# A change to a kernel

A Trainium2 kernel in raw Bass. Each change is traced through the code before it is run; then its result is given, and at the end why.

## The inputs

From the reference program:

~~~python
kernel_name = 'mk_adaln_d1_jaxref_r8_fc2da2'
_drawn_inputs = setup_inputs
def setup_inputs(seed: int=0):
    np.random.seed(seed)
    _w = jnp.asarray
    def _L0_attn_setup():
        import math
        import jax, jax.numpy as jnp
        import numpy as np
        N_HEADS = 16
        LOCAL_HEADS = 8
        GLOBAL_HEADS = N_HEADS - LOCAL_HEADS
        WINDOW = 32
        NEG_INF = -1e+30
        key = jax.random.key(seed)
        ks = jax.random.split(key, 6)
        B, S, E = (1, 512, 128)
        inp = {'hidden_states': jax.random.normal(ks[0], (B, S, E), dtype=jnp.float32), 'Wq': jax.random.normal(ks[1], (E, E), dtype=jnp.float32) * (1.0 / math.sqrt(E)), 'Wk': jax.random.normal(ks[2], (E, E), dtype=jnp.float32) * (1.0 / math.sqrt(E)), 'Wv': jax.random.normal(ks[3], (E, E), dtype=jnp.float32) * (1.0 / math.sqrt(E)), 'Wo': jax.random.normal(ks[4], (E, E), dtype=jnp.float32) * (1.0 / math.sqrt(E)), 'bo': jnp.zeros((E,), dtype=jnp.float32)}
        return inp
    _L0_attn_in = _L0_attn_setup()
    def _L0_ffn_setup():
        import jax, jax.numpy as jnp
        import numpy as np
        E = 16
        H = 128
        F = 256
        TOP_K = 1
        B, S = (2, 128)
        key = jax.random.key(seed)
        ks = jax.random.split(key, 7)
        s = 0.02
        return {'hidden_states': jax.random.normal(ks[0], (B, S, H), jnp.float32), 'w_router': jax.random.normal(ks[1], (E, H), jnp.float32) * s, 'gate_up_proj': jax.random.normal(ks[2], (E, H, 2 * F), jnp.float32) * s, 'down_proj': jax.random.normal(ks[3], (E, F, H), jnp.float32) * s, 'w_gate': jax.random.normal(ks[4], (F, H), jnp.float32) * s, 'w_up': jax.random.normal(ks[5], (F, H), jnp.float32) * s, 'w_down': jax.random.normal(ks[6], (H, F), jnp.float32) * s}
    _L0_ffn_in = _L0_ffn_setup()
    _L0_c = _w((lambda *s: np.random.randn(*s).astype(np.float32) * 0.05)(4, 128))
    _L0_wmod = _w((lambda *s: np.random.randn(*s).astype(np.float32) * 0.05)(128, 6 * 128) * 128 ** (-0.5))
    _d = {'L0_attn_hidden_states': _L0_attn_in['hidden_states'], 'L0_attn_Wq': _L0_attn_in['Wq'], 'L0_attn_Wk': _L0_attn_in['Wk'], 'L0_attn_Wv': _L0_attn_in['Wv'], 'L0_attn_Wo': _L0_attn_in['Wo'], 'L0_attn_bo': _L0_attn_in['bo'], 'L0_ffn_w_router': _L0_ffn_in['w_router'], 'L0_ffn_gate_up_proj': _L0_ffn_in['gate_up_proj'], 'L0_ffn_down_proj': _L0_ffn_in['down_proj'], 'L0_ffn_w_gate': _L0_ffn_in['w_gate'], 'L0_ffn_w_up': _L0_ffn_in['w_up'], 'L0_ffn_w_down': _L0_ffn_in['w_down'], 'L0_c': _L0_c, 'L0_wmod': _L0_wmod}
    _x0 = _d['L0_attn_hidden_states']
    _d['L0_attn_hidden_states'] = jax.random.normal(jax.random.fold_in(jax.random.key(seed), 1), (4, 1024, 128), dtype=_x0.dtype)
    del _x0
    return _d
def setup_inputs(seed=0):
    import zlib
    import numpy as np
    out = dict(_drawn_inputs(seed))
    spreads = {'L0_attn_bo': (0.0, 0.324)}
    factors = {'L0_ffn_w_router': 8.0,
     'L0_ffn_gate_up_proj': 8.0,
     'L0_ffn_down_proj': 8.0,
     'L0_ffn_w_gate': 8.0,
     'L0_ffn_w_up': 8.0,
     'L0_ffn_w_down': 8.0}
    for name, (base, spread) in spreads.items():
        noise = np.random.default_rng([zlib.crc32(name.encode()), seed]).standard_normal(out[name].shape)
        drawn = base * np.exp(spread * noise) if base else spread * noise
        out[name] = jnp.asarray(drawn.astype(out[name].dtype))
    for name, factor in factors.items():
        out[name] = (out[name] * factor).astype(out[name].dtype)
    return out
~~~

## The kernel

This version passes the check below. Parts that the changes do not touch are left out, as marked.

~~~python
from contextlib import ExitStack
import concourse.bass as bass
from concourse import mybir
F32 = mybir.dt.float32
BF16 = mybir.dt.bfloat16
I32 = mybir.dt.int32
ALU = mybir.AluOpType
ACT = mybir.ActivationFunctionType
AX = mybir.AxisListType
P = 128
B, S, E = 4, 1024, 128
TPB = S // P
NT = B * TPB
H, D, WINDOW = 16, 8, 32
# ... lines 15 to 17 left out
NE, F = 16, 256
# ... lines 19 to 23 left out
NU = 2
UNIT = UH * S + TPB * UH * VW
BAND = P + WINDOW
# ... lines 27 to 30 left out
HALF = 512
def adaln_kernel(nc, x, wqT, wkT, wvT, woT, bo, wrT, gate_up, down, wgT, wuT, wdT, cT, wmod, out):
    ctx = ExitStack()
    with ctx:
        def sb(name, shape, dt=F32):
            return ctx.enter_context(nc.sbuf_tensor(name, shape, dt))
        def sem(name):
            return ctx.enter_context(nc.semaphore(name))
        psum = ctx.enter_context(nc.psum_tensor("psum", [P, 8, HALF], F32))
# ... lines 40 to 44 left out
        identb = sb("identb", [P, P], BF16)
        mask_qk = sb("mask_qk", [P, P], BF16)
        mask_kq = sb("mask_kq", [P, P], BF16)
# ... lines 48 to 52 left out
        dense_w = dict(wo=sb("wo", [P, E]), wr=sb("wr", [P, NE]), wg=sb("wg", [P, F]), wu=sb("wu", [P, F]),
                       wd=sb("wd", [P, 2, E]), wo_gated=sb("wo_gated", [P, B, E]),
# ... lines 55 to 59 left out
        setup(nc, sem, psum, work, x, x_sb, wqT, wkT, wvT, bo, bo_sb, cT, wmod, ident, identb, mask_qk, mask_kq,
              mask_lq, mask_lk, mod_cols, mod_rows, q_parts_d, k_parts_d, v_d)
        attention(nc, sem, psum, work, attn_sb, ident, identb, mask_qk, mask_kq, mask_lq, mask_lk, q_parts_d,
                  k_parts_d, v_d, x_sb, bo_sb, mod_rows, dense_w, woT, wrT, wgT, wuT, wdT, sorted_d)
        feed_forward(nc, sem, psum, work, x_sb, attn_sb, ident, mod_cols, mod_rows, dense_w, gate_up, down,
# ... lines 65 to 69 left out
def setup(nc, sem, psum, work, x, x_sb, wqT, wkT, wvT, bo, bo_sb, cT, wmod, ident, identb, mask_qk, mask_kq,
          mask_lq, mask_lk, mod_cols, mod_rows, q_parts_d, k_parts_d, v_d):
    at = [UNIT * NU]
# ... lines 73 to 91 left out
    ones_of = [k_of(work, u) for u in range(NU)]
# ... lines 93 to 106 left out
    def halves(w):
        return [(w * 2 + c, slice(c * HALF, (c + 1) * HALF)) for c in range(2)]
    def over_batches(eng, step):
        with eng.Fori(0, B - 1) as b:
# ... lines 111 to 114 left out
    with nc.Block() as block:
        @block.sync
        def _(sp):
            for s in (*s_stored, s_vstored):
                sp.sem_inc(s, 16)
# ... lines 120 to 125 left out
            with sp.Fori(0, B) as b:
# ... lines 127 to 138 left out
        def _(pool):
# ... lines 140 to 142 left out
            pool.affine_select(out=ident[:, :], in_=ident[:, :], compare_op=ALU.not_equal, fill=1.0, base=0,
                               pattern=[[-1, P]], channel_multiplier=1).then_inc(s_const, 1)
# ... lines 145 to 150 left out
            pool.memset(identb[:, :], 0.0).then_inc(s_zero, 1)
            pool.memset(mask_qk[:, :], 0.0).then_inc(s_zero, 1)
            pool.memset(mask_kq[:, :], 0.0).then_inc(s_zero, 1)
# ... lines 154 to 156 left out
            pool.affine_select(out=identb[:, :], in_=identb[:, :], compare_op=ALU.not_equal, fill=1.0, base=0,
                               pattern=[[-1, P]], channel_multiplier=1).then_inc(s_const, 1)
            pool.affine_select(out=mask_qk[:, :], in_=mask_qk[:, :], compare_op=ALU.is_ge, fill=NEG, base=0,
                               pattern=[[-1, P]], channel_multiplier=1).then_inc(s_const, 1)
            pool.affine_select(out=mask_kq[:, :], in_=mask_kq[:, :], compare_op=ALU.is_ge, fill=NEG, base=0,
                               pattern=[[1, P]], channel_multiplier=-1).then_inc(s_const, 1)
            pool.wait_ge(s_const, 4)
            for j in range(P // WINDOW):
                rows = mask_lq[j * WINDOW:(j + 1) * WINDOW]
                pool.affine_select(out=rows, in_=rows, compare_op=ALU.is_ge, fill=NEG, base=0,
                                   pattern=[[0, TPB], [1, 2 * WINDOW]], channel_multiplier=-1).then_inc(s_const, 1)
                pool.wait_ge(s_const, 5 + 2 * j)
                pool.affine_select(out=rows, in_=rows, compare_op=ALU.is_ge, fill=NEG, base=WINDOW,
                                   pattern=[[0, TPB], [-1, 2 * WINDOW]], channel_multiplier=1).then_inc(s_const, 1)
                pool.wait_ge(s_const, 6 + 2 * j)
            pool.affine_select(out=mask_lk[:, :, :], in_=mask_lk[:, :, :], compare_op=ALU.is_ge, fill=NEG, base=0,
                               pattern=[[0, 2], [1, BAND]], channel_multiplier=-1).then_inc(s_const, 1)
            pool.wait_ge(s_const, 13)
            pool.affine_select(out=mask_lk[:, :, :], in_=mask_lk[:, :, :], compare_op=ALU.is_ge, fill=NEG, base=WINDOW,
                               pattern=[[0, 2], [-1, BAND]], channel_multiplier=1).then_inc(s_const, 1)
            pool.memset(mask_lq[0:WINDOW, 0, 0:WINDOW], NEG).then_inc(s_const, 1)
            pool.wait_ge(s_const, 14)
            with pool.Fori(0, B - 1) as b:
# ... lines 180 to 182 left out
            for u in range(NU):
                pool.memset(ones_of[u][64:96, :], 1.0).then_inc(s_ones, 1)
            pool.wait_ge(s_ones, NU)
            pool.wait_ge(s_bo, 16)
        @block.scalar
        def _(act):
            act.sem_inc(s_v, 2)
# ... lines 190 to 232 left out
        def _(dve):
            dve.sem_inc(s_rest, 4)
# ... lines 235 to 322 left out
                        pe.wait_ge(s_rest, b * 4 + 2 * w + c + 1)
                        pe.matmul(psum[:, 2 + 2 * w + c, :], wt, hT[:, c * HALF:(c + 1) * HALF],
                                  start=True, stop=True).then_inc(s_proj, 1)
                pe.wait_ge(s_v, b * 2 + 2)
                for c in range(2):
                    for t in range(4):
                        mm = pe.matmul(psum[:, 6 + c, t * P:(t + 1) * P], hT[:, (c * 4 + t) * P:(c * 4 + t + 1) * P],
                                       wv_sb, start=True, stop=True)
                    mm.then_inc(s_vproj, 1)
                if follows(b):
                    turn(b + 1)
            over_batches(pe, step)
            pe.wait_ge(s_c, 4)
            pe.wait_ge(s_hT, 2 * B)
            for b in range(B):
                if b > 1:
                    pe.wait_ge(s_rowsb, b - 1)
                pe.matmul(psum[:, b % 2, :], c_bc[:, b, :], wmod_sb[:, 2 * E:6 * E], start=True, stop=True).then_inc(s_rows, 1)
MAX_BANKS = [
    ([(0, 0, 128, 0), (4, 512, 128, 128)], (0, 8, 2)),
    ([(1, 0, 256, 0), (5, 512, 256, 256)], (1, 8, 2)),
    ([(2, 0, 384, 0)], (2, 1, 1)),
    ([(3, 0, 512, 0)], (3, 1, 1)),
    ([(4, 0, 512, 0)], (4, 1, 1)),
    ([(5, 0, 512, 0)], (5, 1, 1)),
    ([(6, 0, 512, 0)], (6, 1, 1)),
    ([(7, 0, 512, 0)], (7, 1, 1)),
    ([(6, 512, 384, 0)], (10, 1, 1)),
    ([(7, 512, 512, 0)], (11, 1, 1)),
# ... lines 352 to 358 stand in the diff
    MAXIMA_L[3:] + [("turn_m", G)]
RING_A = len(FIRST)
RING = RING_A + 1 + 4
def slot_steps(with_next):
    steps = []
    for kb in range(TPB):
        for part in range(4 if kb < 4 else 2):
            steps.append(("score_g", kb, part))
            if part == 1 and kb:
                steps += [("weigh_g", kb - 1, half) for half in range(0 if kb <= 4 else 1, 2)]
    for kt in range(TPB):
        steps.append(("score_l", kt))
        if kt == 0:
            steps += [("weigh_g", TPB - 1, 1), ("out", G)]
        else:
            steps.append(("weigh_l", kt - 1))
        if kt == 2:
            steps += [("turn_o", G, 0), ("turn_o", G, 1)]
    last = [("weigh_l", TPB - 1), ("out", L), ("turn_o", L, 0), ("turn_o", L, 1)]
    if not with_next:
        return steps[:6] + [("turn_m", L)] + steps[6:] + last
    def cost(step):
        if step[0] == "score_g":
            return (S - step[1] * P + P) * (1 if step[1] < 4 else 2)
        if step[0] == "weigh_g":
            return 4 * (HALF if step[2] * 4 + 4 - step[1] > 4 else (step[2] * 4 + 4 - step[1]) * P)
        return {"score_l": 1300, "weigh_l": 1000, "turn_o": 2000, "out": 0}[step[0]]
    ahead = MAXIMA_G[:5] + [("turn_m", L)] + MAXIMA_G[5:]
    spread = steps.index(("score_l", 3))
    each = sum(map(cost, steps[:spread])) / len(ahead)
    mixed, spent = [], 0
    for i, step in enumerate(steps):
        mixed.append(step)
        spent += cost(step)
        while ahead and (spent >= each or i >= spread):
            mixed.append(ahead.pop(0))
            spent -= each
        if step == ("weigh_l", 5):
            mixed.append(("turn_m", G))
    assert not ahead
    return mixed + MAXIMA_L[:1] + last[:2] + MAXIMA_L[1:] + last[2:]
def attention(nc, sem, psum, work, attn_sb, ident, identb, mask_qk, mask_kq, mask_lq, mask_lk, q_parts_d,
              k_parts_d, v_d, x_sb, bo_sb, mod_rows, dense_w, woT, wrT, wgT, wuT, wdT, sorted_d):
    at = [0]
    def part(n, dt=F32):
        a = work[:, at[0]:at[0] + n]
        at[0] += n
        return a
    q_rep, k_rep, v_u = [], [], []
    for u in range(NU):
        q_rep.append(q_of(work, u).rearrange("p (h s) -> p h s", h=UH))
        k_rep.append(k_of(work, u).rearrange("p (h s) -> p h s", h=UH))
        part(UH * S)
        v_u.append(part(TPB * UH * VW).rearrange("p (t h w) -> p t h w", t=TPB, h=UH))
    probs = [part(4 * S).rearrange("p (h s) -> p h s", h=4) for _ in range(2)]
    o_sb = part(S)
    maxima = [part(4 * 12).rearrange("p (h n) -> p h n", h=4) for _ in (G, L)]
    left = [part(4 * TPB).rearrange("p (h t) -> p h t", h=4) for _ in (G, L)]
    m_parts = [part(NPART * 4 * TPB // 2).bitcast(BF16).rearrange("p (i h t) -> p i h t", i=NPART, h=4) for _ in (G, L)]
    zero = part(4 * TPB).rearrange("p (h t) -> p h t", h=4)
    m_rows = [part(P // 2).bitcast(BF16) for _ in (G, L)]
    inv = [part(16).rearrange("p (t h) -> p t h", t=4) for _ in range(2)]
    sign = part(B * E).rearrange("p (b m) -> p b m", b=B)
# ... lines 422 to 427 stand in the diff
    s_weigh = sem("weighed")
    s_out_free = sem("outputs_copied")
    s_max = [sem("global_maxima_ready"), sem("local_maxima_ready")]
    s_pairs = sem("maxima_paired")
    s_zero = sem("zeros_made")
    s_split = sem("maxima_split_steps")
    s_mparts = [sem("global_maxima_split"), sem("local_maxima_split")]
    s_mrows = [sem("global_max_rows_ready"), sem("local_max_rows_ready")]
    s_m = [sem("global_max_rows_in"), sem("local_max_rows_in")]
    s_inv, s_attn = sem("sums_inverted"), sem("attention_written")
    s_dense_w, s_dense_steps, s_blank = sem("dense_weights_in"), sem("dense_weights_gated"), sem("blank_rows_out")
    LOADS = 16 * 9
    ROWS = 16 * NPART
    def over_slots(eng, slot):
        with eng.Fori(0, B - 1) as b:
            for u in range(NU):
                slot(b, u, b * NU + u, True)
        for u in range(NU):
            slot(B - 1, u, (B - 1) * NU + u, u < NU - 1)
    with nc.Block() as block:
        @block.sync
        def _(sp):
            def load(b, u, quad):
                h0, to = 4 * (u + NU * quad), slice(4 * quad, 4 * quad + 4)
                cols = bass.ds(b * S, S)
                def parts(of, i0, i1):
                    return of[h0:h0 + 4, i0:i1, :, cols].rearrange("h i d s -> (i d) h s")
                for r in range(NPART):
                    row = r * NPART * D
                    sp.dma_start(q_rep[u][row:row + NPART * D, to, :], parts(q_parts_d, 0, NPART)).then_inc(s_load[u][quad], 16)
                    cut = row + (NPART - r) * D
                    sp.dma_start(k_rep[u][row:cut, to, :], parts(k_parts_d, r, NPART)).then_inc(s_load[u][quad], 16)
                    if r:
                        sp.dma_start(k_rep[u][cut:row + NPART * D, to, :], parts(k_parts_d, 0, r)).then_inc(s_load[u][quad], 16)
                vals = v_d[bass.ds(b, 1)].rearrange("o p (t h w) -> (o p) t h w", t=TPB, h=H)
                sp.dma_start(v_u[u][:, :, to, :], vals[:, :, h0:h0 + 4, :]).then_inc(s_load[u][quad], 16)
            def rows(u, quad, unit):
                sp.wait_ge(s_mrows[quad], unit + 1)
                for i in range(NPART):
                    sp.dma_start(q_rep[u][KS + i:KS + i + 1, 4 * quad:4 * quad + 4, :],
                                 m_rows[quad][i * 4 * TPB:(i + 1) * 4 * TPB, :]).then_inc(s_m[quad], 16)
            sp.sem_inc(s_m[L], 16)
            load(0, 0, G)
            load(0, 0, L)
            load(0, 1, G)
            rows(0, G, 0)
            load(0, 1, L)
            for name, w in (("wo", woT), ("wr", wrT), ("wg", wgT), ("wu", wuT)):
                sp.dma_start(dense_w[name][:, :], w).then_inc(s_dense_w, 16)
            sp.dma_start(dense_w["wd"][:, :, :], wdT.rearrange("(c p) e -> p c e", p=P)).then_inc(s_dense_w, 16)
            sp.wait_ge(s_zero, 3)
            sp.dma_start(sorted_d[NE * REGION:, :].rearrange("(r p) e -> p r e", p=P),
                         dense_w["blank"][:, NE:2 * NE, :]).then_inc(s_blank, 16)
            def slot(b, u, s, more):
                rows(u, L, s)
                if not isinstance(b, int):
                    sp.wait_ge(s_weigh, s * STEPS + TPB + 2)
                    load(b + 1, u, G)
                if more:
                    rows(1 - u, G, s + 1)
                if not isinstance(b, int):
                    sp.wait_ge(s_weigh, s * STEPS + STEPS + 2)
                    load(b + 1, u, L)
            over_slots(sp, slot)
            sp.wait_ge(s_blank, 16)
            for quad in (G, L):
                sp.wait_ge(s_m[quad], B * NU * ROWS + 16 * quad)
        @block.gpsimd
        def _(pool):
            def split(quad, unit):
                pool.wait_ge(s_max[quad], unit + 1)
                m = maxima[quad][:, :, 0:TPB]
                n = unit * 8 + quad * 4
                pool.tensor_tensor(m_parts[quad][:, 0], zero, m, ALU.subtract).then_inc(s_split, 1)
                pool.wait_ge(s_split, n + 1)
                pool.tensor_tensor(left[quad], m, m_parts[quad][:, 0], ALU.add).then_inc(s_split, 1)
                pool.wait_ge(s_split, n + 2)
                pool.tensor_tensor(m_parts[quad][:, 1], zero, left[quad], ALU.subtract).then_inc(s_split, 1)
                pool.wait_ge(s_split, n + 3)
                pool.tensor_tensor(left[quad], left[quad], m_parts[quad][:, 1], ALU.add).then_inc(s_split, 1)
                pool.wait_ge(s_split, n + 4)
                pool.tensor_tensor(m_parts[quad][:, 2], zero, left[quad], ALU.subtract).then_inc(s_mparts[quad], 1)
            pool.memset(zero, 0.0).then_inc(s_zero, 1)
            pool.memset(dense_w["blank"][:, :, 0:E], 0.0).then_inc(s_zero, 1)
# ... lines 512 to 519 stand in the diff
                                                     (sign, sign, 1.0, ALU.subtract), (size, g, sign, ALU.mult),
                                                     (size, size, 0.25, ALU.max), (g, size, sign, ALU.mult))):
                    if isinstance(b, float):
                        pool.tensor_scalar(out, a, b, None, op).then_inc(s_gates, 1)
                    else:
                        pool.tensor_tensor(out, a, b, op).then_inc(s_gates, 1)
                    pool.wait_ge(s_gates, (0 if j == 0 else 6) + i + 1)
            for b in range(B):
                pool.tensor_tensor(size[:, b, :], mod_rows[:, b, 0, :], bo_sb[:, :], ALU.mult).then_inc(s_gates, 1)
            pool.wait_ge(s_gates, 12 + B)
            for b in range(B):
# ... lines 531 to 545 stand in the diff
            act.sem_inc(s_out_free, 1)
            def slot(b, u, s, more):
                n = r = turned = 0
                for step in slot_steps(more):
                    if step[0] in ("max_g", "max_l", "turn_m", "turn_o"):
                        r += 1
                        turned = r if step[0] == "turn_o" else turned
                    elif step[0] in ("score_g", "score_l"):
                        kt = step[1] + (TPB if step[0] == "score_l" else 0)
                        to = probs[kt % 2]
                        bank = 2 * (n % 2)
                        act.wait_ge(s_score, s * SCORES + n + 1)
                        first = step[0] == "score_l" or step[2] == 0
                        if first:
                            act.wait_ge(s_weigh, s * STEPS + kt + 1)
                        if step[0] == "score_l":
                            dst = to[:, :, 0:BAND].rearrange("p (a c) q -> p a c q", a=2)
                            src = psum[:, bank:bank + 2, 0:2 * BAND].rearrange("p a (c q) -> p a c q", c=2)
                        elif step[1] < 4:
                            cols = S - step[1] * P
                            dst = to[:, step[2], 0:cols]
                            src = psum[:, bank:bank + 2, :].rearrange("p a q -> p (a q)")[:, 0:cols]
                        else:
                            cols = S - step[1] * P
                            dst = to[:, 2 * step[2]:2 * step[2] + 2, 0:cols]
                            src = psum[:, bank:bank + 2, 0:cols]
                        act.activation(dst, src, ACT.Exp).then_inc(s_exp, 1)
                        n += 1
                    elif step[0] == "out":
                        act.wait_ge(s_weigh, s * STEPS + (step[1] + 1) * TPB + 2)
                        act.wait_ge(s_ring, RING_A + s * RING + turned)
                        act.activation(o_sb, psum[:, 6:8, :].rearrange("p a q -> p (a q)"), ACT.Copy).then_inc(s_out_free, 1)
            over_slots(act, slot)
        @block.vector
        def _(dve):
            dve.memset(psum[:, 6:8, :], 0.0).then_inc(s_init, 1)
            dve.sem_inc(s_ring_free, 2)
            def run(step, s, n, pair):
                kind = step[0]
                bank = psum[:, 4 + pair]
                dve.wait_ge(s_ring, n + 1)
                if kind == "max_g":
# ... lines 588 to 590 left out
                    dve.tensor_reduce(maxima[G][:, h, first:first + by * (count - 1) + 1:by],
                                      bank[:, 0:count * cols].rearrange("p (c k) -> p c k", c=count), AX.X,
                                      ALU.max).then_inc(s_ring_free, 1)
                elif kind == "max_l":
                    _, h = step
                    dve.tensor_reduce(maxima[L][:, h, 0:TPB], bank.rearrange("p (t k) -> p t k", t=TPB), AX.X,
                                      ALU.max).then_inc(s_ring_free, 1)
                elif kind == "turn_m":
                    quad = step[1]
                    if s is not None:
                        dve.wait_ge(s_m[quad], (s + 1) * ROWS if quad == G else s * ROWS + 16)
                    dve.tensor_copy(m_rows[quad][0:96, :], bank.bitcast(BF16)[0:96, 0:P]).then_inc(s_mrows[quad], 1)
                    dve.wait_ge(s_mrows[quad], 1 if s is None else s + 2 - quad)
                    dve.sem_inc(s_ring_free, 1)
            def after(step, n):
                if step == ("max_g", 3, len(MAX_BANKS) - 1):
                    dve.wait_ge(s_ring_free, n + 3)
                    m = maxima[G]
                    dve.tensor_tensor(m[:, :, 4:8], m[:, :, 4:8], m[:, :, 8:12], ALU.max).then_inc(s_max[G], 1)
                elif step == ("max_l", 3):
                    dve.wait_ge(s_ring_free, n + 3)
                    dve.sem_inc(s_max[L], 1)
# ... lines 613 to 615 left out
            def slot(b, u, s, more):
                n = 0
                for step in slot_steps(more):
                    if step[0] in ("max_g", "max_l", "turn_m"):
                        run(step, s, RING_A + s * RING + n, (RING_A + n) % 2)
                        after(step, RING_A + s * RING + n)
                        n += 1
                    elif step[0] == "turn_o":
                        _, quad, c = step
                        h0 = 4 * (u + NU * quad)
                        bank = psum[:, 4 + (RING_A + n) % 2].rearrange("p (t h w) -> p t h w", t=4, h=4)
                        k = s * 4 + quad * 2 + c
                        dve.wait_ge(s_ring, RING_A + s * RING + n + 1)
                        dve.reciprocal(inv[c], bank[:, :, :, D]).then_inc(s_inv, 1)
                        dve.wait_ge(s_inv, k + 1)
                        dve.tensor_tensor(
                            attn_sb[:, bass.ds(b * TPB + 4 * c, 4), h0 * D:(h0 + 4) * D].rearrange("p t (h d) -> p t h d", h=4),
                            bank[:, :, :, 0:D], inv[c].unsqueeze(3).broadcast_to([P, 4, 4, D]),
                            ALU.mult).then_inc(s_ring_free, 1)
                        n += 1
            over_slots(dve, slot)
        @block.tensor
        def _(pe):
# ... lines 639 to 641 left out
            def run(step, u, batch, unit, n, pair):
                kind = step[0]
                if step == ("max_g", 0, 0):
                    pe.wait_ge(s_load[u][G], (batch + 1) * LOADS)
                if step == ("max_l", 0):
                    pe.wait_ge(s_load[u][L], (batch + 1) * LOADS)
                if kind == "turn_m":
                    quad = step[1]
                    pe.wait_ge(s_mparts[quad], unit + 1)
                    bank = ring_bank(n, pair)
                    pe.transpose(bank.bitcast(BF16)[0:96, 0:P], m_parts[quad].rearrange("p i h t -> p (i h t)"),
                                 identb[:, :]).then_inc(s_ring, 1)
                    return
                bank = ring_bank(n, pair)
                if kind == "max_g":
                    _, h, i = step
                    for qt, k0, cols, to in MAX_BANKS[i][0]:
                        last = k0 + cols == (qt + 1) * P
                        mm = pe.matmul(bank[:, to:to + cols], q_rep[u][0:KS, h, qt * P:(qt + 1) * P],
                                       k_rep[u][0:KS, h, k0:k0 + cols], start=True, stop=not last)
                        if last:
                            mm = pe.matmul(bank[:, to + cols - P:to + cols], identb[:, :], mask_qk[:, :],
                                           start=False, stop=True)
                else:
                    _, h = step
                    pe.matmul(bank, identb[:, :], mask_lq[:, :, :].rearrange("p t k -> p (t k)"), start=True, stop=False,
                              skip_group_check=True)
                    for t in range(TPB):
                        for j in range(P // WINDOW):
                            q0 = t * P + j * WINDOW
                            k0 = max(q0 - WINDOW, 0)
                            c0 = t * 2 * WINDOW + k0 - (q0 - WINDOW)
                            cols = q0 + WINDOW - k0
                            mm = pe.matmul(bank[j * WINDOW:(j + 1) * WINDOW, c0:c0 + cols],
                                           q_rep[u][0:KS, 4 + h, q0:q0 + WINDOW], k_rep[u][0:KS, 4 + h, k0:k0 + cols],
                                           start=False, stop=True, skip_group_check=True)
                mm.then_inc(s_ring, 1)
            pe.sem_inc(s_weigh, 2)
            pe.wait_ge(s_init, 1)
            for n, step in enumerate(FIRST):
                run(step, 0, 0, 0, n, n % 2)
            def slot(b, u, s, more):
                n = r = 0
                for step in slot_steps(more):
                    kind = step[0]
                    if kind == "score_g":
                        _, kb, i = step
                        if kb == 0 and i == 0:
                            pe.wait_ge(s_m[G], (s + 1) * ROWS)
                        pe.wait_ge(s_exp, s * SCORES + n + 1)
                        cols = S - kb * P
                        for h in ([i] if kb < 4 else [2 * i, 2 * i + 1]):
                            for c0 in range(0, cols, HALF):
                                bank = 2 * (n % 2) + (c0 // HALF if kb < 4 else h % 2)
# ... lines 696 to 704 stand in the diff
                        kt = step[1]
                        if kt == 0:
                            pe.wait_ge(s_m[L], (s + 1) * ROWS + 16)
                        pe.wait_ge(s_exp, s * SCORES + n + 1)
                        w = min(BAND, S - kt * P)
                        for a in range(2):
                            bank = 2 * (n % 2) + a
                            pe.matmul(psum[:, bank, 0:2 * BAND], identb[:, :],
                                      mask_lk[:, :, :].rearrange("p c q -> p (c q)"), start=True, stop=False,
                                      skip_group_check=True)
                            for c in range(2):
                                h = 4 + 2 * a + c
                                mm = pe.matmul(psum[:, bank, c * BAND:c * BAND + w], k_rep[u][0:KM, h, kt * P:(kt + 1) * P],
                                               q_rep[u][0:KM, h, kt * P:kt * P + w], start=False, stop=True,
                                               skip_group_check=True)
                        mm.then_inc(s_score, 1)
                        n += 1
# ... lines 722 to 728 stand in the diff
                        w = (half + 1) * HALF - q0
                        for h in range(4):
                            mm = pe.matmul(psum[32 * h:32 * h + VW, 6 + half, q0 - half * HALF:HALF], v_u[u][:, kb, h, :],
                                           probs[kb % 2][:, h, q0 - kb * P:q0 - kb * P + w], start=kb == 0,
                                           stop=kb == (3 if half == 0 else 7), skip_group_check=True)
                        if half == 1:
                            mm.then_inc(s_weigh, 1)
                    elif kind == "weigh_l":
                        kt = step[1]
                        pe.wait_ge(s_exp, s * SCORES + 24 + kt + 1 + 2)
                        if kt == 0:
                            pe.wait_ge(s_out_free, s * 2 + 2)
                        end = min(kt * P + BAND, S)
                        for half in range(2):
                            q0, q1 = max(kt * P, half * HALF), min(end, (half + 1) * HALF)
                            if q1 <= q0:
                                continue
                            first = kt == 0 or (half == 1 and kt == 3)
                            for h in range(4):
                                mm = pe.matmul(psum[32 * h:32 * h + VW, 6 + half, q0 - half * HALF:q1 - half * HALF],
                                               v_u[u][:, kt, 4 + h, :], probs[kt % 2][:, h, q0 - kt * P:q1 - kt * P],
                                               start=first, stop=True, skip_group_check=True)
                        mm.then_inc(s_weigh, 1)
                    elif kind == "turn_o":
                        _, quad, c = step
                        pe.wait_ge(s_out_free, s * 2 + quad + 2)
                        bank = ring_bank(RING_A + s * RING + r, (RING_A + r) % 2)
                        for t in range(4):
                            mm = pe.transpose(bank[:, t * P:(t + 1) * P], o_sb[:, (4 * c + t) * P:(4 * c + t + 1) * P], ident[:, :])
                        mm.then_inc(s_ring, 1)
                        r += 1
                    elif kind in ("max_g", "max_l", "turn_m"):
                        ahead = step != ("turn_m", L)
# ... lines 762 to 764 left out
            over_slots(pe, slot)
def feed_forward(nc, sem, psum, work, x_sb, attn_sb, ident, mod_cols, mod_rows, dense_w, gate_up, down,
# ... lines 767 to 775 left out
    dense(nc, sem, psum, x_sb, attn_sb, ident, mod_cols, mod_rows, dense_w, gate_up, down, sorted_d, w_all,
# ... lines 777 to 780 left out
def dense(nc, sem, psum, x_sb, attn_sb, ident, mod_cols, mod_rows, dense_w, gate_up, down, sorted_d, w_all,
          expert, tile_row, part):
    wr, wg, wu = dense_w["wr"][:, :], dense_w["wg"][:, :], dense_w["wu"][:, :]
    wo_gated, wd_gated = dense_w["wo_gated"], dense_w["wd_gated"]
# ... lines 785 to 797 left out
    before, ones = part(P // 2).bitcast(BF16), part(P // 2).bitcast(BF16)
# ... lines 799 to 823 left out
    tile = [slice(t * P, (t + 1) * P) for t in range(4)]
    shape = [P, 4, NE]
    def half(b, c, more=0):
        return b * 2 + c + more, b + (c + more) // 2, (c + more) % 2
    def tiles_of(t, b, c):
        return t[:, bass.ds(b * TPB + 4 * c, 4), :]
    def exists(b, c, more):
        return not isinstance(b, int) or b * 2 + c + more < HALVES
    def over_halves(eng, step):
        with eng.Fori(0, B - 1) as b:
# ... lines 834 to 837 left out
    def blank_tails(eng, parity):
        eng.wait_ge(s_freed, 1)
        for e in range(parity, NE, 2):
            row = eng.value_load(free_i[0:1, e:e + 1], min_val=0, max_val=NE * REGION - P)
            eng.dma_start(sorted_d[bass.ds(row, P), :], dense_w["blank"][:, e, :]).then_inc(s_tail, 16)
    with nc.Block() as block:
# ... lines 844 to 854 left out
        def _(pool):
            small = dict(allow_small_or_imprecise_dtypes=True)
            pool.memset(half_neg, -0.5).then_inc(s_c, 1)
            pool.iota(lower, pattern=[[-1, NE]], base=NE, channel_multiplier=0, **small).then_inc(s_c, 1)
            pool.iota(free_row, pattern=[[REGION, NE]], base=0, channel_multiplier=0, **small).then_inc(s_c, 1)
            pool.iota(token.bitcast(I32), pattern=[[P, NT]], base=0, channel_multiplier=1).then_inc(s_c, 1)
# ... lines 861 to 863 left out
            pool.affine_select(out=before, in_=before, compare_op=ALU.is_gt, fill=0.0, base=0,
                               pattern=[[1, P]], channel_multiplier=-1).then_inc(s_c, 1)
            def norm(b, c, more):
                n, _, _ = half(b, c, more)
                pool.wait_ge(s_ve, n + 1)
                pool.tensor_tensor(rstd, ve, half_neg, ALU.pow).then_inc(s_rstd, 1)
            def scale(b, c, more):
                n, _, _ = half(b, c, more)
# ... lines 872 to 879 left out
            pool.iota(first_row, pattern=[[REGION, NE]], base=0, channel_multiplier=0, **small).then_inc(s_tc, 1)
            pool.iota(steps_of, pattern=[[P, NT]], base=0, channel_multiplier=0, **small).then_inc(s_tc, 1)
            pool.iota(slots, pattern=[[1, ET]], base=0, channel_multiplier=0, **small).then_inc(s_tc, 1)
            pool.memset(tri16, 1.0).then_inc(s_tc, 1)
            pool.wait_ge(s_tc, 4)
            pool.affine_select(out=tri16, in_=tri16, compare_op=ALU.is_ge, fill=0.0, base=0,
                               pattern=[[1, NE], [-1, NE]], channel_multiplier=0).then_inc(s_tc, 1)
            def step(b, c):
# ... lines 888 to 894 left out
                pool.sem_inc(s_begun, 1)
# ... lines 896 to 899 left out
                pool.sem_inc(s_free, 1)
            over_halves(pool, step)
        @block.scalar
        def _(act):
            def copy_attn(b, c, more):
                n, b2, c2 = half(b, c, more)
# ... lines 906 to 908 left out
            def copy_attnT(b, c, more):
                n, _, _ = half(b, c, more)
# ... lines 911 to 914 left out
            def modulate(b, c, more):
                n, b2, _ = half(b, c, more)
# ... lines 917 to 926 left out
            act.sem_inc(s_silu, 1)
# ... lines 928 to 944 left out
        def _(dve):
            dve.sem_inc(s_act, 1)
            dve.sem_inc(s_rows, 1)
            dve.sem_inc(s_free, 2)
            dve.sem_inc(s_r, 1)
# ... lines 950 to 954 left out
            def residual(b, c, more):
                n, b2, c2 = half(b, c, more)
# ... lines 957 to 970 left out
            def norm(b, c, more):
                n, b2, c2 = half(b, c, more)
# ... lines 973 to 981 left out
            def make_h2(b, c, more):
                n, b2, c2 = half(b, c, more)
# ... lines 984 to 993 left out
            def step(b, c):
                n, _, _ = half(b, c)
                done = [n * 9 + 1]
                def then(ins):
                    done[0] = done[0] + 1
                    ins.then_inc(s_r, 1)
                    dve.wait_ge(s_r, done[0])
# ... lines 1001 to 1060 left out
            table(dve.tensor_tensor(cmp_s, slots.unsqueeze(2).broadcast_to([P, ET, NE]), all_ends, ALU.is_ge))
# ... lines 1062 to 1072 left out
        def _(pe):
            def turn_attn(b, c, more):
                n, _, _ = half(b, c, more)
                pe.wait_ge(s_stage, n + 1)
                if more == 2:
                    pe.wait_ge(s_x3, b * 2 + c + 1)
                elif c == 1:
# ... lines 1080 to 1083 left out
            def project(b, c, more):
                n, b2, _ = half(b, c, more)
# ... lines 1086 to 1092 left out
            def turn_norm(b, c, more):
                n, _, _ = half(b, c, more)
# ... lines 1095 to 1106 left out
            pe.sem_inc(s_x3, 1)
            def step(b, c):
                n, _, _ = half(b, c)
                pe.wait_ge(s_h2T, n + 1)
                for t in range(4):
                    mm = pe.matmul(psum[:, 3, t * NE:(t + 1) * NE], h2T[:, tile[t]], wr, start=True, stop=True)
                mm.then_inc(s_log, 1)
                pe.wait_ge(s_silu, n + 1)
                for f in range(2):
                    mm = pe.matmul(psum[:, 4 + f, :], wg[:, f * P:(f + 1) * P], h2T, start=True, stop=True)
# ... lines 1117 to 1120 left out
                for f in range(2):
                    mm = pe.matmul(psum[:, 6 + f, :], wu[:, f * P:(f + 1) * P], h2T, start=True, stop=True)
# ... lines 1123 to 1147 left out
def experts(nc, sem, psum, ident, sorted_d, expert_d, w_all, expert, tile_row, part):
# ... lines 1149 to 1161 left out
    def over_tiles(eng, step):
        for c in range(4):
            step(0, c)
        with eng.Fori(0, LOOPS) as i:
# ... lines 1166 to 1169 left out
    def wait(eng, s, i, per, more):
        if not isinstance(i, int) or per * i + more > 0:
            eng.wait_ge(s, i * per + more)
    def exists(i, c):
        return not isinstance(i, int) or i * 8 + c < ET
    with nc.Block() as block:
        @block.sync
        def _(sp):
# ... lines 1178 to 1182 left out
            with sp.Fori(0, LOOPS) as i:
# ... lines 1184 to 1187 left out
        def _(pool):
            def step(i, c):
                wait(pool, s_yout, i, 8, c + 1)
                pool.sem_inc(s_told, 1)
# ... lines 1192 to 1294 left out
def kernel(L0_attn_hidden_states, L0_attn_Wq, L0_attn_Wk, L0_attn_Wv, L0_attn_Wo, L0_attn_bo, L0_ffn_w_router,
# ... lines 1296 to 1300 left out
    given = [
        ("x", L0_attn_hidden_states), ("wqT", np.transpose(L0_attn_Wq)), ("wkT", np.transpose(L0_attn_Wk)),
        ("wvT", np.transpose(L0_attn_Wv)), ("woT", np.transpose(L0_attn_Wo)), ("bo", L0_attn_bo),
        ("wrT", np.transpose(L0_ffn_w_router)), ("gate_up", L0_ffn_gate_up_proj), ("down", L0_ffn_down_proj),
        ("wgT", np.transpose(L0_ffn_w_gate)), ("wuT", np.transpose(L0_ffn_w_up)), ("wdT", np.transpose(L0_ffn_w_down)),
# ... lines 1306 to 1317 left out
~~~

## The check

Each version is built for the chip and then run in the instruction-level simulator with its race detector on. The run must end, and the outputs must be finite and agree with the reference within bounds. A version can fail by a data race, a semaphore race, a deadlock, NaN or inf, wrong values, a read of memory that it has not written, or a refusal by the build. The simulator fills memory that was never written with NaN and refuses most reads of bytes that still belong to an earlier tile. The race detector takes semaphore waits and drains, with what follows from them, as order. Queue order serves between TensorE's matmuls and transposes, except in the row-tile case below; on another engine it does not order a compute instruction's write after an earlier compute instruction's read, whatever the distance. It also counts as data races, when nothing orders them, two engines on one PSUM bank and 32-partition quadrant, reads included; two matmuls from different row tiles of one tiling mode into one bank and quadrant; and two Pool instructions in which different Q7 cores both read or both write the same 16 partitions, the cores being counted from each operand's start partition. A wait on an engine's compute instruction covers its earlier compute instructions. Most reads of SBUF or PSUM bytes last written under another tensor's name are refused, padding included.

## Change 1, to the kernel above

~~~diff
--- before.py
+++ after.py
@@ -352,7 +352,8 @@
 ]
 G, L = 0, 1
 STEPS = 2 * TPB
-SCORES = 4 * 4 + 4 * 2 + TPB
+SCORES_G = 4 * 4 + 4 * 2
+SCORES = SCORES_G + TPB
 MAXIMA_G = [("max_g", h, n) for h in range(4) for n in range(len(MAX_BANKS))]
 MAXIMA_L = [("max_l", h) for h in range(4)]
 FIRST = MAXIMA_G[:8] + MAXIMA_L[:1] + MAXIMA_G[8:20] + MAXIMA_L[1:2] + MAXIMA_G[20:32] + MAXIMA_L[2:3] + MAXIMA_G[32:] + \
@@ -422,6 +423,7 @@
     size = part(B * E).rearrange("p (b m) -> p b m", b=B)
     s_init = sem("attention_memory_set")
     s_gates = sem("gate_steps")
+    s_masked, s_seen = sem("global_weights_masked"), sem("weights_seen")
     s_load = [[sem(f"unit{u}_global_heads_in"), sem(f"unit{u}_local_heads_in")] for u in range(NU)]
     s_score, s_exp = sem("scores_ready"), sem("score_buffers_free")
     s_ring, s_ring_free = sem("ring_filled"), sem("ring_banks_free")
@@ -512,8 +514,6 @@
             pool.iota(dense_w["blank"][:, :, E:E + 1].bitcast(I32), pattern=[[P, 2 * NE], [0, 1]], base=NT * P,
                       channel_multiplier=1).then_inc(s_zero, 1)
             pool.wait_ge(s_zero, 3)
-            split(G, 0)
-            split(L, 0)
             for j in (0, 3):
                 g = mod_rows[:, :, j, :]
                 for i, (out, a, b, op) in enumerate(((sign, g, 0.0, ALU.is_ge), (sign, sign, 2.0, ALU.mult),
@@ -531,15 +531,32 @@
                 xb = x_sb[:, b * TPB:(b + 1) * TPB, :]
                 pool.tensor_tensor(xb, xb, size[:, b, :].unsqueeze(1).broadcast_to([P, TPB, E]),
                                    ALU.add).then_inc(s_gates, 1)
-            with pool.Fori(0, B * NU - 1) as unit:
-                split(G, unit + 1)
-                split(L, unit + 1)
             pool.wait_ge(s_dense_w, 80)
             for b in range(B):
                 pool.tensor_tensor(dense_w["wo_gated"][:, b], dense_w["wo"][:, :], mod_rows[:, b, 0, :],
                                    ALU.mult).then_inc(s_dense_steps, 1)
                 pool.tensor_tensor(dense_w["wd_gated"][:, b], dense_w["wd"][:, :, :],
                                    mod_rows[:, b, 3:4, :].broadcast_to([P, 2, E]), ALU.mult).then_inc(s_dense_steps, 1)
+            split(G, 0)
+            split(L, 0)
+            def slot(b, u, s, more):
+                n = 0
+                for step in slot_steps(more):
+                    if step[0] == "score_g":
+                        _, kb, i = step
+                        heads = slice(i, i + 1) if kb < 4 else slice(2 * i, 2 * i + 2)
+                        diagonal = probs[kb % 2][:, heads, 0:P]
+                        pool.wait_ge(s_exp, s * SCORES + n + 3)
+                        pool.sem_inc(s_seen, 1)
+                        pool.affine_select(out=diagonal, in_=diagonal, compare_op=ALU.is_ge, fill=0.0, base=0,
+                                           pattern=[[0, heads.stop - heads.start], [1, P]],
+                                           channel_multiplier=-1).then_inc(s_masked, 1)
+                        n += 1
+                    elif step == MAXIMA_G[-1]:
+                        split(G, s + 1)
+                    elif step == MAXIMA_L[-1]:
+                        split(L, s + 1)
+            over_slots(pool, slot)
         @block.scalar
         def _(act):
             act.sem_inc(s_exp, 2)
@@ -696,9 +713,7 @@
                                 w = min(HALF, cols - c0)
                                 mm = pe.matmul(psum[:, bank, 0:w], k_rep[u][0:KM, h, kb * P:(kb + 1) * P],
                                                q_rep[u][0:KM, h, kb * P + c0:kb * P + c0 + w],
-                                               start=True, stop=c0 > 0)
-                                if c0 == 0:
-                                    mm = pe.matmul(psum[:, bank, 0:P], identb[:, :], mask_kq[:, :], start=False, stop=True)
+                                               start=True, stop=True)
                         mm.then_inc(s_score, 1)
                         n += 1
                     elif kind == "score_l":
@@ -722,7 +737,7 @@
                     elif kind == "weigh_g":
                         _, kb, half = step
                         done = (4 * (kb + 1) if kb < 4 else 16 + 2 * (kb - 3))
-                        pe.wait_ge(s_exp, s * SCORES + done + 2)
+                        pe.wait_ge(s_masked, s * SCORES_G + done)
                         if kb == 0 and half == 0:
                             pe.wait_ge(s_out_free, s * 2 + 1)
                         q0 = max(kb * P, half * HALF)
~~~

### Trace

1. The diff, hunk by hunk.
 - Hunk 1: adds `SCORES_G` = 4·4 + 4·2 = 24. `SCORES` = 24 + 8 = 32 stays.
 - Hunk 2: adds the semaphores `s_masked` and `s_seen`.
 - Hunk 3: removes `split(G, 0)` and `split(L, 0)` after `pool.wait_ge(s_zero, 3)` on Pool. Touches `m_parts`, `left`, `s_split`, `s_mparts`.
 - Hunk 4: removes the `Fori` of splits. After the `wo_gated`/`wd_gated` loop it puts `split(G, 0)`, `split(L, 0)` and a `slot` that masks `probs` with `affine_select` and runs later splits.
 - Hunk 5: removes the `identb`/`mask_kq` matmul from `score_g`; the score matmul gets `stop=True`. Banks 0 to 3.
 - Hunk 6: `weigh_g` waits on `s_masked` in place of `s_exp`.

2. Hunk 1 by count. `slot_steps` emits `score_g` four times for kb 0..3 and twice for kb 4..7, which is 16 + 8 = 24 per slot. `weigh_l` already used the literal 24 as its offset. The constant agrees.

3. Hunk 4, the mask itself. `probs` is laid out key partition, head, query. The fill test is q − k >= 0 from `pattern=[[0, nh], [1, P]]` and `channel_multiplier=-1`, so queries at or after the key stay and others become 0. That is the pattern that built `mask_kq`. ACT writes `to[:, step[2], 0:cols]` for kb < 4 and `to[:, 2 * step[2]:2 * step[2] + 2, 0:cols]` otherwise; `heads` picks the same heads, and columns 0:P are the diagonal block, since column 0 is query kb·P. The operand is in SBUF, which GpSimd may touch. Does Exp of an unmasked score overflow? Queries and keys have eight dimensions of roughly unit spread, so a future score exceeds the causal maximum by far less than 88, and the select replaces it. The values close.

4. Hunk 4, the order of mask and Exp. `act.sem_inc(s_exp, 2)` starts the count at 2, and activation n of slot s raises it to 32s + n + 3. Pool waits `s * SCORES + n + 3`. For s=0, n=0 this is 3; for n=23 it is 26; for s=7, n=23 it is 250. Each equals the count after exactly that activation, and all `score_g` steps precede `score_l`, so the Pool n matches. Closed by that wait.

5. Hunk 6. `s_masked` rises once per `score_g`. `done` is 4 for kb=0, 16 for kb=3, 18 for kb=4, 24 for kb=7. With `s * SCORES_G + done`, the first wait is 4, the last 7·24 + 24 = 192, the total produced by 8 slots. PE therefore reads after both Exp and mask, through Pool. ACT reuses a buffer after `s_weigh` reaches 16s + kt + 1; with the initial 2, that means weigh kt−2 is complete, and that weigh followed its masks. The write-after-write between Pool and ACT closes as well.

6. Hunk 5. The group is now one matmul with start and stop on it, width w up to 512, into bank `2 * (n % 2) + ...`. PE still waits `s_exp` at 32s + n + 1 before writing, so ACT has finished with that bank pair. `mm` is the last matmul in every case. Nothing is left open.

7. Hunks 3 and 4, the moved splits. The order on Pool is now: memsets and iota, `wait_ge(s_zero, 3)`, gate steps, additions into `x_sb`, then `pool.wait_ge(s_dense_w, 80)`, the eight gating multiplies, and only then `split(G, 0)`. Who raises `s_dense_w`? SP does: four loads in the `for name, w in (...)` loop and one for `wd`, 5·16 = 80. All five must be issued and landed.

8. What stands before those loads on SP? The sequence is `load(0, 0, G)`, `load(0, 0, L)`, `load(0, 1, G)`, `rows(0, G, 0)`, `load(0, 1, L)`, then the dense loads. `rows(0, G, 0)` opens with `sp.wait_ge(s_mrows[quad], unit + 1)`, that is `s_mrows[G]` >= 1. The Trainium skill's DMA page says a semaphore wait happens on the issuing sequencer before dispatch, so nothing after the wait is issued until it is met.

9. Who raises `s_mrows[G]` to 1? The `turn_m` branch on Vector: `dve.tensor_copy(m_rows[quad][0:96, :], ...).then_inc(s_mrows[quad], 1)`, after `dve.wait_ge(s_ring, n + 1)`. Its self-wait is `1 if s is None else s + 2 - quad`: with s None the first copy makes 1, and slot s gives s + 2 for G. That leaves no room for a primed count on `s_mrows[G]`. `FIRST` ends in `[("turn_m", G)]`, so the first copy belongs to the last step of `FIRST`.

10. That `s_ring` count comes from the PE transpose in `turn_m`. It is preceded by `pe.wait_ge(s_mparts[quad], unit + 1)`, with unit 0 in `run(step, 0, 0, 0, n, n % 2)`, so `s_mparts[G]` >= 1. The only printed increment of `s_mparts` is the last `tensor_tensor` of `split`.

11. Does the chain close on itself? Pool reaches `split(G, 0)` only past `s_dense_w` >= 80. SP issues those loads only past `s_mrows[G]` >= 1. Vector raises that only after the PE transpose. PE transposes only past `s_mparts[G]` >= 1, which comes from `split(G, 0)`. Each of the four waits for the next. In the old order the split ran before the dense wait, so SP got past `rows(0, G, 0)` without needing Pool to have passed it.

12. Could another engine supply one link? `s_dense_w` is created in `attention`, and every printed load on it is on SP behind `rows`. The unseen Vector lines 613 to 615 and PE lines 639 to 641 are short; the unit-0 waits in steps 9 and 10 already account exactly for the first copy and first split. No printed line frees the cycle, and it depends on no timing: every schedule reaches it.

13. The remaining waits of the new loop. After `MAXIMA_G[-1]`, `split(G, s + 1)` waits `s_max[G]` >= s + 2, raised by Vector's `after` in the same slot. PE also interleaves those maxima with scores in `slot_steps` order. The `split` counts `n = unit * 8 + quad * 4` keep the order G then L per unit, as `ahead` ends with G and `MAXIMA_L` comes later. No second fault shows here.

14. Weighing: the masking logic, counts and buffer reuse all hold on paper. The displaced `split(G, 0)` behind `pool.wait_ge(s_dense_w, 80)` forms a cycle Pool → SP → Vector → PE → Pool before the first slot. It is certain on every schedule, and it comes before any output of the attention block. The forecast is a deadlock in the attention block, with SP held at `rows(0, G, 0)` and Pool at the dense-weight wait.

Verdict before the run: it deadlocks (chance of passing: 3 in 100).

### Result

The version deadlocked.

~~~text
DeadlockException: Deadlock detected!
simulate(): machine quiescent with 18 timeline(s) still parked — deadlock:
  core 0 I-2102: parked on SemWait { wait: SyncWait { sync_type: semaphore, id: 143, ant_name: Some("ring_filled"), wait_mode: sem_ge_imm, wait_value: Some(45), wait_reg: None }, receive_overhead_ns: 7 }
  core 0 I-3044: parked on SemWait { wait: SyncWait { sync_type: semaphore, id: 152, ant_name: Some("global_maxima_split"), wait_mode: sem_ge_imm, wait_value: Some(1), wait_reg: None }, receive_overhead_ns: 12 }
  core 0 I-680: parked on SemWait { wait: SyncWait { sync_type: semaphore, id: 154, ant_name: Some("global_max_rows_ready"), wait_mode: sem_ge_imm, wait_value: Some(1), wait_reg: None }, receive_overhead_ns: 0 }
  core 0 I-7845: parked on SemWait { wait: SyncWait { sync_type: semaphore, id: 141, ant_name: Some("scores_ready"), wait_mode: sem_ge_reg, wait_value: None, wait_reg: Some("Activation_tmp_1443") }, receive_overhead_ns: 4 }
  core 0 I-903: parked on SemWait { wait: SyncWait { sync_type: semaphore, id: 160, ant_name: Some("dense_weights_in"), wait_mode: sem_ge_imm, wait_value: Some(80), wait_reg: None }, receive_overhead_ns: 35 }
[cut]
~~~

## Trying a fix

Steps 7 to 11 found this. The message, cut at its end, parks I-903 on `dense_weights_in` 80, I-3044 on `global_maxima_split` 1 and I-680 on `global_max_rows_ready` 1. The first two splits must precede Pool's dense-weight wait; their original place supplies that, and masking stays.

~~~diff
--- before.py
+++ after.py
@@ -515,4 +515,6 @@
                       channel_multiplier=1).then_inc(s_zero, 1)
             pool.wait_ge(s_zero, 3)
+            split(G, 0)
+            split(L, 0)
             for j in (0, 3):
                 g = mod_rows[:, :, j, :]
@@ -538,6 +540,4 @@
                 pool.tensor_tensor(dense_w["wd_gated"][:, b], dense_w["wd"][:, :, :],
                                    mod_rows[:, b, 3:4, :].broadcast_to([P, 2, E]), ALU.mult).then_inc(s_dense_steps, 1)
-            split(G, 0)
-            split(L, 0)
             def slot(b, u, s, more):
                 n = 0
~~~

The splits now need only `s_zero` and the maxima of `FIRST`, so SP passes `rows(0, G, 0)` and brings the dense weights. The `s_split` counts stay in order. A hidden fault could lie in the mask loop, but its waits reach 250 on `s_exp` and 192 on `s_masked`, and later splits wait only on maxima issued earlier. The remaining risk is an unmasked `Exp` overflow or a left-out line; both look small. Chance of passing: 90 in 100.

The patched version passed the check.

The pass confirms that the ring is gone and that the masking waits, their counts and the value bounds hold together in the simulator; the patched version was not run on a chip. It cures the fault and keeps all of the masking; only the first two splits return to their old place. The cause's "must precede Pool's dense-weight wait" is too strong: `split(L, 0)` is no link of the ring, and issuing the five dense loads on SP before `rows(0, G, 0)` would break it too. The waits on `s_masked` that reach 192 are PE's in `weigh_g`; the mask loop on Pool only raises that count.

## Why change 1 failed

An engine's queue stops at an unmet wait, so work placed behind that wait cannot help to meet it. The code and the message decide this, and the Trainium skill's DMA page agrees that the issuing sequencer waits before dispatch. Before the change, the first global split stood ahead of Pool's dense-weight wait. The waits are real semaphores, so a chip would likely hang too (not run).

The trace in hindsight. Steps 7 to 11 decided it, and they hold. Step 3 rested on a guess about score size, "far less than 88"; the patched version settles only that these inputs give accepted values. Step 12 set aside unseen Vector and PE lines; the parked waits show that no line there freed the ring. Step 13's remaining order and the counts of steps 4 to 6 are supported in the simulator by the patched version, which keeps them.

To carry over. When work on one queue moves behind an existing wait, follow that wait to the queue that feeds it and check whether an earlier wait there needs the moved work, directly or through other queues.
